# A change to a kernel

A Trainium2 kernel in Tile. Each change is traced through the code before it is run; then its result is given, and at the end why.

## The inputs

From the reference program:

~~~python
kernel_name = 'mk_xattn_ffn_d2_seqx_r4_9ff374'
~~~

The reference program's inputs, by name, type and shape:

~~~text
x: float32 [2, 512, 1024]
ctx_4096: float32 [2, 1024, 1024]
mask_BxSxS2_ff0: float32 [2, 512, 1024]
L0_xattn_x1_scale: float32 [1]
L0_xattn_x1_zp: float32 [1]
L0_xattn_x2_scale: float32 [1]
L0_xattn_x2_zp: float32 [1]
L0_ffn_W: float32 [1024, 1024]
L0_ffn_b: float32 [1024]
L0_ffn_A: float32 [8, 16, 1024]
L0_ffn_B: float32 [8, 1024, 16]
L0_ffn_router_W: float32 [8, 1024]
L0_ffn_router_b: float32 [8]
L1_xattn_wq: float32 [1024, 4096]
L1_xattn_wk: float32 [1024, 1024]
L1_xattn_wv: float32 [1024, 1024]
L1_xattn_wo: float32 [4096, 1024]
L1_ffn_W_up: float32 [1024, 1024]
L1_ffn_gate_w: float32 [4, 1024]
L1_ffn_expert_bias: float32 [4]
L1_ffn_lora_A: float32 [4, 8, 1024]
L1_ffn_lora_B: float32 [4, 1024, 8]
~~~

## The kernel

This version passes the check below.

~~~python
from contextlib import ExitStack
from itertools import chain
import numpy as np
import concourse.bass as bass
import concourse.tile as tile
from concourse import mybir
from concourse._compat import with_exitstack
from concourse.bass import ts
from concourse.masks import make_identity
F32 = mybir.dt.float32
BF16 = mybir.dt.bfloat16
AF = mybir.ActivationFunctionType
ALU = mybir.AluOpType
AX = mybir.AxisListType
P = 128
B, S, D = 2, 512, 1024
S2 = 1024
NH, NKV, DH = 32, 8, 128
GRP = NH // NKV
E0, R0 = 8, 16
E1, R1 = 4, 8
Q_START, Q_END = 179, S - 1
LORA_SCALING = 2.0
EPS = 1e-5
QMAX = 255.0
RND = 12582912.0
QMID = 128.0
NT = S // P
NC = D // P
NKT = S2 // P
HALF = 512
ATT_SCALE = float(np.float32(1.0) / np.sqrt(np.float32(DH)))
@with_exitstack
def decoder_kernel(
    ctx: ExitStack,
    tc: tile.TileContext,
    x_in: bass.AP,
    ctx_in: bass.AP,
    ctxT_in: bass.AP,
    maskT_in: bass.AP,
    qparams: dict,
    w0T: bass.AP,
    b0: bass.AP,
    a0T: bass.AP,
    bl0T: bass.AP,
    r0T: bass.AP,
    rb0: bass.AP,
    wq: bass.AP,
    wk: bass.AP,
    wv: bass.AP,
    wo: bass.AP,
    wupT: bass.AP,
    gaT: bass.AP,
    ebias: bass.AP,
    bl1T: bass.AP,
    cos_in: bass.AP,
    sin_in: bass.AP,
    out: bass.AP,
):
    nc = tc.nc
    const = ctx.enter_context(tc.tile_pool(name="const", bufs=1))
    sb = ctx.enter_context(tc.tile_pool(name="sb", bufs=1))
    ps = ctx.enter_context(tc.tile_pool(name="ps", bufs=2, space=bass.MemoryType.PSUM))
    dr = ctx.enter_context(tc.tile_pool(name="dr", bufs=1, space=bass.MemoryType.DRAM))
    n_tiles = [0]
    def new(shape, tag, bufs, dtype=F32):
        n_tiles[0] += 1
        return sb.tile(list(shape), dtype, tag=tag, name=f"{tag}_{n_tiles[0]}", bufs=bufs)
    def u8(shape, dtype=F32):
        return new(shape, "u8", 14, dtype)
    def u4(shape, dtype=F32):
        return new(shape, "u4", 17, dtype)
    def u2(shape, dtype=F32):
        return new(shape, "u2", 10, dtype)
    def small(shape):
        return new(shape, "small", 16)
    def ps_wide():
        n_tiles[0] += 1
        return ps.tile([P, D], F32, tag="wide", name=f"wide_{n_tiles[0]}", bufs=2)
    def ps_b(shape=(P, HALF), dtype=F32):
        n_tiles[0] += 1
        return ps.tile(list(shape), dtype, tag="b", name=f"b_{n_tiles[0]}", bufs=4)
    def ps_tr():
        return ps_b((P, 4, P))
    def spill(shape, name):
        return dr.tile(list(shape), F32, tag=name, name=name, bufs=1)
    ident = const.tile([P, P], F32, name="ident")
    make_identity(nc, ident)
    eps_t = const.tile([P, 1], F32, name="eps_t")
    nc.gpsimd.memset(eps_t, EPS)
    prefer = const.tile([P, E1], F32, name="prefer")
    for e in range(E1):
        nc.gpsimd.memset(prefer[:, e : e + 1], float(E1 - e))
    sel = const.tile([P, E0], F32, name="sel")
    nc.vector.tensor_reduce(sel, ident.rearrange("p (e r) -> p e r", r=R0), AX.X, ALU.add)
    qp = {}
    for name, ap in qparams.items():
        t = const.tile([P, 1], F32, name=f"qp_{name}")
        nc.gpsimd.dma_start(t, ap.partition_broadcast(P))
        qp[name] = t
    for side in ("x1", "x2"):
        t = const.tile([P, 1], F32, name=f"qp_inv_{side}")
        nc.vector.reciprocal(t, qp[f"{side}_scale"])
        qp[f"{side}_inv"] = t
    c_x1 = const.tile([P, 1], F32, name="c_x1")
    c_x2 = const.tile([P, 1], F32, name="c_x2")
    for c_t, side in ((c_x1, "x1"), (c_x2, "x2")):
        nc.vector.tensor_scalar(c_t, qp[f"{side}_zp"], -1.0, QMID, ALU.mult, ALU.add)
    kc2 = const.tile([P, 1], F32, name="kc2")
    nc.vector.tensor_scalar_mul(kc2, c_x2, float(D))
    s12 = const.tile([P, 1], F32, name="s12")
    nc.vector.tensor_tensor(s12, qp["x1_scale"], qp["x2_scale"], ALU.mult)
    ident_b = const.tile([P, P], BF16, name="ident_b")
    nc.vector.tensor_copy(ident_b, ident)
    ones_b = const.tile([P, P], BF16, name="ones_b")
    nc.vector.memset(ones_b, 1.0)
    rb_t = const.tile([P, E0], F32, name="rb_t")
    nc.gpsimd.dma_start(rb_t, rb0.partition_broadcast(P))
    eb_t = const.tile([P, E1], F32, name="eb_t")
    nc.gpsimd.dma_start(eb_t, ebias.partition_broadcast(P))
    r0_t = const.tile([P, NC, E0], F32, name="r0_t")
    nc.gpsimd.dma_start(r0_t, r0T.rearrange("(c p) e -> p c e", p=P))
    NGA = E1 + E1 * R1
    ga_t = const.tile([P, NC, NGA], F32, name="ga_t")
    nc.gpsimd.dma_start(ga_t, gaT.rearrange("(c p) e -> p c e", p=P))
    cos_t = [const.tile([P, HALF], F32, name="cos_t"), None]
    sin_t = [const.tile([P, HALF], F32, name="sin_t"), None]
    evac = [0]
    def copy_out(dst, src):
        evac[0] += 1
        if evac[0] % 2:
            nc.scalar.copy(dst, src)
        else:
            nc.vector.tensor_copy(dst, src)
    def moments(x_t, mv):
        stats = small([P, 2, 6])
        for i in range(2):
            nc.vector.bn_stats(stats[:, i, :], x_t[:, ts(i, HALF)])
        nc.vector.bn_aggr(mv, stats)
    def scaled(x_t, mean, rstd):
        h = u4([P, D])
        nc.vector.tensor_scalar(h, x_t, mean, rstd, ALU.subtract, ALU.mult)
        return h
    def layernorm(x_t):
        mv = small([P, 2])
        moments(x_t, mv)
        rstd = small([P, 1])
        nc.scalar.activation(rstd, mv[:, 1:2], AF.Sqrt, bias=eps_t)
        nc.vector.reciprocal(rstd, rstd)
        return scaled(x_t, mv[:, 0:1], rstd)
    def all_moments(b):
        mv, ready = small([P, NT, 2]), []
        for t in range(NT):
            moments(rows(b, t), mv[:, t, :])
            yield ready
        rstd = small([P, NT])
        nc.scalar.activation(rstd, mv[:, :, 1], AF.Sqrt, bias=eps_t)
        yield ready
        nc.vector.reciprocal(rstd, rstd)
        ready += [(mv[:, t, 0:1], rstd[:, t : t + 1]) for t in range(NT)]
        yield ready
    def quantized(dst, src, side):
        nc.vector.tensor_scalar(
            src, src, qp[f"{side}_inv"], qp[f"{side}_zp"], ALU.mult, ALU.add
        )
        nc.vector.tensor_scalar(src, src, 0.0, QMAX, ALU.max, ALU.min)
        nc.vector.tensor_scalar(dst, src, RND, RND + QMID, ALU.add, ALU.subtract)
    def transposed(src, dsts):
        tr = ps_wide().rearrange("p (i n) -> p i n", n=P)
        for i in range(NC):
            nc.tensor.transpose(tr[:, i, :], src[:, ts(i, P)], ident)
        nc.scalar.copy(dsts[0], tr[:, 0:4, :])
        nc.vector.tensor_copy(dsts[1], tr[:, 4:8, :])
    def rope(dst, acc, half, scale):
        for _ in rope_steps(dst, acc, half, scale, nc.vector):
            pass
    def rope_steps(dst, acc, half, scale, eng):
        rot = u2([P, HALF])
        nc.scalar.activation(rot[0:64, :], acc[64:128, :], AF.Copy, scale=scale)
        nc.scalar.activation(rot[64:128, :], acc[0:64, :], AF.Copy, scale=scale)
        yield
        nc.vector.scalar_tensor_tensor(
            dst, acc, scale, cos_t[half], ALU.mult, ALU.mult
        )
        eng.tensor_tensor(rot, rot, sin_t[half], ALU.mult)
        eng.tensor_tensor(dst, dst, rot, ALU.add)
    def left_sums(eng, *args):
        return last_of(left_steps(eng, *args))
    def right_sums(eng, *args):
        return last_of(right_steps(eng, *args))
    def last_of(steps):
        for result in steps:
            pass
        return result
    def left_steps(eng, a11, a12, a21, a22, fresh):
        s1 = fresh()
        eng.tensor_tensor(s1, a21, a22, ALU.add)
        yield
        s2 = fresh()
        eng.tensor_tensor(s2, s1, a11, ALU.subtract)
        yield
        eng.tensor_tensor(a21, a11, a21, ALU.subtract)
        yield
        s4 = fresh()
        eng.tensor_tensor(s4, a12, s2, ALU.subtract)
        yield [a11, a12, s4, a22, s1, s2, a21]
    def right_steps(eng, b11, b12, b21, b22, fresh):
        t1 = fresh()
        eng.tensor_tensor(t1, b12, b11, ALU.subtract)
        yield
        t2 = fresh()
        eng.tensor_tensor(t2, b22, t1, ALU.subtract)
        yield
        eng.tensor_tensor(b12, b22, b12, ALU.subtract)
        yield
        t4 = fresh()
        eng.tensor_tensor(t4, b21, t2, ALU.subtract)
        yield [b11, b21, b22, t4, t1, t2, b12]
    def seven(product, emit):
        banks = {}
        for i in (1, 2, 6, 7, 5, 4, 3):
            first = {2: 1, 4: 7, 3: 5}.get(i, i)
            if i == first:
                banks[i] = ps_b()
            acc = banks[first]
            product(i, acc, i == first)
            if i == 1:
                u, c22, c21 = u2([P, HALF]), None, None
                nc.scalar.copy(u, acc)
            elif i == 2:
                emit(0, 0, acc)
            elif i == 6:
                nc.vector.tensor_tensor(u, u, acc, ALU.add)
            elif i == 7:
                c22 = u2([P, HALF])
                nc.vector.tensor_tensor(c22, u, acc, ALU.add)
            elif i == 5:
                nc.vector.tensor_tensor(c22, c22, acc, ALU.add)
                emit(1, 1, c22)
            elif i == 4:
                c21 = u2([P, HALF])
                nc.vector.tensor_tensor(c21, u, acc, ALU.add)
                emit(1, 0, c21)
            else:
                nc.vector.tensor_tensor(u, u, acc, ALU.add)
                emit(0, 1, u)
            yield
    def seven_onto(product, place, order=(1, 6, 2, 7, 5, 4, 3), u_first=False):
        banks = {}
        places = {2: (0, 0), 7: (1, 1), 5: (1, 1), 4: (1, 0), 3: (0, 1)}
        def add(c, what):
            nc.gpsimd.tensor_tensor(c, c, what, ALU.add)
        for i in order:
            first = {2: 1, 4: 7, 3: 5}.get(i, i)
            if i == first:
                banks[i] = ps_b()
            acc = banks[first]
            product(i, acc, i == first)
            if i == 1:
                u = u2([P, HALF])
                nc.scalar.copy(u, acc)
            elif i == 6:
                nc.vector.tensor_tensor(u, u, acc, ALU.add)
                if u_first:
                    for k in (5, 4, 3):
                        add(place(*places[k]), u)
            else:
                c = place(*places[i])
                nc.vector.tensor_tensor(c, c, acc, ALU.add)
                if i != 2 and i != 7 and not u_first:
                    add(c, u)
            yield
    def pair(a, b):
        for _ in range(2):
            next(a)
            yield
            next(b)
            yield
        yield from a
        yield from b
    def weave(main, side, every, skip=0):
        for i, _ in enumerate(main):
            if i >= skip and (i - skip) % every == 0:
                next(side, None)
    def advance(stretches, n):
        for _ in range(n):
            next(stretches)
    def accumulate(acc, pairs, start):
        for k, (lhsT, rhs) in enumerate(pairs):
            nc.tensor.matmul(
                acc,
                lhsT,
                rhs,
                start=start and k == 0,
                stop=k == len(pairs) - 1,
                skip_group_check=True,
            )
    def quad_weights(dram, q):
        raw = []
        for mh in range(2):
            for ch in range(2):
                w = u4([P, 4, 256])
                nc.sync.dma_start(w, dram[q, mh, ch])
                raw.append(w)
        return quad_sums(raw)
    def quad_sums(raw):
        return left_sums(nc.vector, *raw, lambda: u4([P, 4, 256]))
    x = [None] * B
    def rows(b, t):
        return x[b][t // 2][:, t % 2, :]
    def halves():
        return [u8([P, 2, D]) for _ in range(2)]
    kT_d = [[spill([P, S2], f"kT{b}_{g}") for g in range(NKV)] for b in range(B)]
    v_d = [[spill([P, NKT, 256], f"v{b}_{g}") for g in range(NKV // 2)] for b in range(B)]
    x_d = [[spill([P, 2, D], f"x{b}_{i}") for i in range(2)] for b in range(B)]
    q_d = [[spill([P, S], f"q{b}_{hd}") for hd in range(NH)] for b in range(B)]
    wo_d = [{i: spill([P, 2, HALF], f"wo{g}_{i}") for i in (4, 5, 6, 7)} for g in range(NKV)]
    def context_quarter(b, ch, kh, queue):
        t = u8([P, 4, HALF])
        queue.dma_start(
            t,
            ctxT_in[b, ts(ch, 4 * P), ts(kh, HALF)].rearrange("(c p) n -> p c n", p=P),
        )
        return t
    def context_sums(quarters):
        return right_sums(nc.vector, *quarters, lambda: u8([P, 4, HALF]))
    def quantized_product(b):
        x[b] = halves()
        for t in range(NT):
            nc.sync.dma_start(rows(b, t), x_in[b, ts(t, P), :])
        q2 = [u8([P, 4, D], BF16) for _ in range(2)]
        for k in range(NKT):
            c_t = u4([P, D])
            nc.sync.dma_start(c_t, ctx_in[b, ts(k, P), :])
            quantized(q2[k // 4][:, k % 4, :], c_t, "x2")
            if k % 2:
                yield
        x1T = u8([P, NC, S], BF16)
        rsum, l1s = [], []
        def turned(t):
            tr = ps_wide().bitcast(BF16)[:, 0 : NC * P].rearrange("p (c n) -> p c n", c=NC)
            for c in range(NC):
                nc.tensor.transpose(tr[:, c, :], l1s[t][:, ts(c, P)], ident_b)
            copy_out(x1T[:, :, ts(t, P)], tr)
        for t in range(NT):
            h = layernorm(rows(b, t))
            l1 = u2([P, D], BF16)
            quantized(l1, h, "x1")
            r = small([P, 1])
            nc.scalar.activation(h, l1, AF.Copy, accum_out=r)
            nc.vector.tensor_scalar(r, r, c_x2, None, ALU.mult)
            rsum.append(r)
            l1s.append(l1)
            if t > 1:
                turned(t - 2)
            yield
        turned(NT - 2)
        yield
        turned(NT - 1)
        cs = ps_wide()
        for n in range(2):
            for k in range(NKT):
                nc.tensor.matmul(
                    cs[:, ts(n, HALF)],
                    ones_b,
                    q2[k // 4][:, k % 4, ts(n, HALF)],
                    start=(k == 0),
                    stop=(k == NKT - 1),
                )
        csum = u4([P, D])
        nc.vector.tensor_scalar(csum, cs, kc2, c_x1, ALU.add, ALU.mult)
        yield
        for t in range(NT):
            acc = ps_wide()
            for n in range(2):
                for c in range(NC):
                    nc.tensor.matmul(
                        acc[:, ts(n, HALF)],
                        x1T[:, c, ts(t, P)],
                        q2[c // 4][:, c % 4, ts(n, HALF)],
                        start=(c == 0),
                        stop=(c == NC - 1),
                    )
            y = u4([P, D])
            nc.vector.scalar_tensor_tensor(y, acc, rsum[t], csum, ALU.add, ALU.add)
            xs = rows(b, t)
            nc.vector.scalar_tensor_tensor(xs, y, s12, xs, ALU.mult, ALU.add)
            yield
    def keys(b, q, ctx_ops, w):
        def group(m):
            def product(i, acc, start):
                accumulate(
                    acc,
                    [(w[i - 1][:, c, ts(m, P)], ctx_ops[i - 1][:, c, :]) for c in range(4)],
                    start,
                )
            def emit(i, j, src):
                dst = u2([P, HALF]) if (i, j) == (0, 0) else src
                rope(dst, src, j, 1.0)
                nc.sync.dma_start(kT_d[b][4 * q + 2 * i + m][:, ts(j, HALF)], dst)
            return seven(product, emit)
        return group(0), group(1)
    def values(b, q, ctx_ops, w):
        def blocks(kp):
            def product(i, acc, start):
                for n in range(2):
                    accumulate(
                        acc[:, ts(n, 256)],
                        [
                            (ctx_ops[i - 1][:, c, ts(2 * kp + n, P)], w[i - 1][:, c, :])
                            for c in range(4)
                        ],
                        start and n == 0,
                    )
            def emit(i, j, src):
                if (i, j) == (0, 0):
                    dst = u2([P, HALF])
                    nc.scalar.copy(dst, src)
                    src = dst
                nc.sync.dma_start(
                    v_d[b][2 * q + i][:, 4 * j + 2 * kp : 4 * j + 2 * kp + 2, :],
                    src.rearrange("p (k n) -> p k n", k=2),
                )
            return seven(product, emit)
        return blocks(0), blocks(1)
    def transposed_norm(b, places, ready=None):
        h = None
        for t in range(NT + 1):
            ahead = None
            if t < NT:
                ahead = scaled(rows(b, t), *ready[t]) if ready else layernorm(rows(b, t))
            if t:
                transposed(h, [places[j][t - 1] for j in range(2)])
            h = ahead
            yield
    def normed(b, tile, n, ready=None):
        if n == 2:
            hs = [tile([P, 4, S]) for _ in range(2)]
            quarters = [[hs[ch][:, :, ts(th, 256)] for ch in range(2)] for th in range(2)]
        else:
            quarters = [[tile([P, 4, 256]) for _ in range(2)] for _ in range(2)]
        steps = transposed_norm(
            b,
            [[quarters[t // 2][j][:, :, ts(t % 2, P)] for t in range(NT)] for j in range(2)],
            ready,
        )
        return quarters, steps
    def token_sums(quarters, fresh):
        return left_sums(
            nc.vector, quarters[0][0], quarters[0][1], quarters[1][0], quarters[1][1], fresh
        )
    def chunk(quarters, c, t):
        return quarters[t // 2][c // 4][:, c % 4, ts(t % 2, P)]
    def matrix(dram, tile, n):
        parts = []
        for i in range(4 // n):
            quarters = []
            for ch in range(2):
                for nh in range(2):
                    t = tile([P, n, HALF])
                    nc.sync.dma_start(
                        t,
                        dram[4 * P * ch + n * P * i : 4 * P * ch + n * P * (i + 1), ts(nh, HALF)].rearrange(
                            "(c p) n -> p c n", p=P
                        ),
                    )
                    quarters.append(t)
            parts.append(right_sums(nc.vector, *quarters, lambda: tile([P, n, HALF])))
        return lambda i, c: parts[c // n][i - 1][:, c % n, :]
    def linear(b, h_ops, w_ops, tT, bl):
        def blocks(s):
            lora = {2: (0, 0), 4: (1, 0), 5: (1, 1), 3: (2, 1)}
            def product(i, acc, start):
                pairs = [
                    (h_ops[i - 1][:, c, ts(s, P)], w_ops(i, c))
                    for c in range(4)
                ]
                if i in lora:
                    th, nh = lora[i]
                    pairs.append((tT()[th][:, ts(s, P)], bl[:, ts(nh, HALF)]))
                accumulate(acc, pairs, start)
            return seven_onto(
                product,
                lambda i, j: rows(b, 2 * i + s)[:, ts(j, HALF)],
                (1, 2, 6, 7, 5, 4, 3),
                True,
            )
        return pair(blocks(0), blocks(1))
    def split_tokens(tT, diff):
        nc.vector.tensor_tensor(diff, tT[:, 0:256], tT[:, 256:S], ALU.subtract)
        return tT[:, 0:256], tT[:, 256:S], diff
    def routed(b, quarters, a_t, b_t, result):
        for t in range(NT):
            nc.gpsimd.tensor_tensor(rows(b, t), rows(b, t), b_t, ALU.add)
        qm = small([P, 2, NC])
        for j in range(2):
            cs = slice(4 * j, 4 * j + 4)
            nc.vector.tensor_reduce(
                qm[:, 0, cs], quarters[0][j][:, :, Q_START:], AX.X, ALU.add
            )
            nc.vector.tensor_reduce(
                qm[:, 1, cs], quarters[1][j][:, :, : Q_END - 256], AX.X, ALU.add
            )
        nc.vector.tensor_tensor(qm[:, 0, :], qm[:, 0, :], qm[:, 1, :], ALU.add)
        nc.vector.tensor_scalar_mul(qm[:, 0, :], qm[:, 0, :], 1.0 / (Q_END - Q_START))
        yield
        yield
        racc = ps_b()
        for c in range(NC):
            nc.tensor.matmul(
                racc[:, :E0],
                qm[:, 0, c : c + 1].to_broadcast([P, P]),
                r0_t[:, c, :],
                start=(c == 0),
                stop=(c == NC - 1),
            )
        lg = small([P, E0])
        nc.vector.tensor_tensor(lg, racc[:, :E0], rb_t, ALU.add)
        nmx = small([P, 1])
        nc.vector.tensor_reduce(nmx, lg, AX.X, ALU.max, negate=True)
        ssum = small([P, 1])
        nc.scalar.activation(lg, lg, AF.Exp, bias=nmx, accum_out=ssum)
        nc.vector.reciprocal(ssum, ssum)
        nc.vector.tensor_tensor(lg, lg, sel, ALU.mult)
        rt = small([P, 1])
        nc.vector.tensor_reduce(rt, lg, AX.X, ALU.add)
        nc.vector.tensor_scalar(rt, rt, ssum, LORA_SCALING, ALU.mult, ALU.mult)
        yield
        yield
        yield
        tacc = ps_b()
        for th in range(2):
            for c in range(NC):
                nc.tensor.matmul(
                    tacc[:, ts(th, 256)],
                    a_t[:, c, :],
                    quarters[th][c // 4][:, c % 4, :],
                    start=(c == 0),
                    stop=(c == NC - 1),
                )
        tT, diff = u2([P, S]), u2([P, 256])
        nc.vector.tensor_scalar(tT, tacc, rt, None, ALU.mult)
        result[b] = split_tokens(tT, diff)
        yield
    def queries(q, h_ops, w, later=None):
        def head(m):
            def product(i, acc, start):
                accumulate(
                    acc,
                    [(w[i - 1][:, c, ts(m, P)], h_ops[i - 1][:, c, :]) for c in range(4)],
                    start,
                )
            def finish(i, j, src):
                dst = u2([P, HALF]) if (i, j) == (0, 0) else src
                eng = nc.vector if later is None else nc.gpsimd
                yield from rope_steps(dst, src, 0, ATT_SCALE, eng)
                nc.sync.dma_start(q_d[j][4 * q + 2 * i + m], dst)
            def emit(i, j, src):
                steps = finish(i, j, src)
                next(steps)
                if later is None:
                    next(steps, None)
                else:
                    later.append(steps)
            return seven(product, emit)
        return head(0), head(1)
    def output_sums(g):
        raw = []
        for kh in range(2):
            t = u8([P, 2, 2, HALF])
            nc.sync.dma_start(
                t,
                wo[ts(2 * g + kh, 2 * P), :].rearrange("(i p) (j n) -> p j i n", p=P, j=2),
            )
            raw.append(t)
        sums = u8([P, 2, 2, HALF])
        places = iter([sums[:, 0], sums[:, 1], raw[1][:, 0]])
        ops = right_sums(
            nc.vector, raw[0][:, 0], raw[0][:, 1], raw[1][:, 0], raw[1][:, 1], lambda: next(places)
        )
        for i in (4, 5, 6, 7):
            nc.sync.dma_start(wo_d[g][i], ops[i - 1])
    def output_operand(g, i):
        t = u4([P, 2, HALF])
        if i < 4:
            kh, nh = {1: (0, 0), 2: (1, 0), 3: (1, 1)}[i]
            nc.sync.dma_start(
                t,
                wo[ts(2 * g + kh, 2 * P), ts(nh, HALF)].rearrange("(i p) n -> p i n", p=P),
            )
        else:
            nc.sync.dma_start(t, wo_d[g][i])
        return t
    def over_partitions(src, op, negate=False):
        src = src.rearrange("p (q t) -> p t q", t=NT)
        tr = ps_wide()[:, 0:HALF].rearrange("p (t q) -> p t q", t=NT)
        for t in range(NT):
            nc.tensor.transpose(tr[:, t, :], src[:, t, :], ident)
        r = small([P, NT])
        nc.vector.tensor_reduce(r, tr, AX.X, op, negate=negate)
        return r
    def to_row(col):
        n_tiles[0] += 1
        row = dr.tile([S], F32, tag="row", name=f"row_{n_tiles[0]}", bufs=8)
        nc.scalar.dma_start(row.rearrange("(p t) -> p t", t=NT), col)
        return row
    def from_row(row):
        t = u2([P, S])
        nc.scalar.dma_start(t, row.partition_broadcast(P))
        return t
    mask = [None] * 4
    class Head:
        def __init__(self, n, kv, oT):
            self.b, self.hd = n // NH, n % NH
            self.kT, self.v = kv
            self.oT = oT
            self.qT = u2([P, S])
            nc.sync.dma_start(self.qT, q_d[self.b][self.hd])
            self.e = []
        def scores(self, j):
            if j % 2 == 0:
                self.e.append(u8([P, 4, S]))
            sc = ps_wide()
            for n in range(2):
                nc.tensor.matmul(
                    sc[:, ts(n, HALF)],
                    self.kT[:, ts(2 * j + n, P)],
                    self.qT,
                    start=True,
                    stop=True,
                )
            if self.hd == 0:
                mask[j] = u4([P, 2, S])
                nc.sync.dma_start(
                    mask[j],
                    maskT_in[self.b, ts(j, 2 * P), :].rearrange("(k p) q -> p k q", p=P),
                )
            js = slice(2 * (j % 2), 2 * (j % 2) + 2)
            nc.vector.tensor_tensor(
                self.e[j // 2][:, js, :], sc.rearrange("p (k q) -> p k q", k=2), mask[j], ALU.add
            )
        def tree(self):
            e = self.e
            m = self.m = u4([P, 2, S])
            nc.vector.tensor_tensor(m, e[0][:, 0:2, :], e[0][:, 2:4, :], ALU.max)
            yield
            nc.vector.tensor_tensor(m, m, e[1][:, 0:2, :], ALU.max)
            yield
            nc.vector.tensor_tensor(m, m, e[1][:, 2:4, :], ALU.max)
            yield
            nc.vector.tensor_tensor(m[:, 0, :], m[:, 0, :], m[:, 1, :], ALU.max)
            yield
        def turn_maximum(self):
            self.nmx = over_partitions(self.m[:, 0, :], ALU.max, True)
            self.nmx = to_row(self.nmx)
        def turn_sum(self):
            den = over_partitions(self.d[:, 0, :], ALU.add)
            nc.vector.reciprocal(den, den)
            self.den = to_row(den)
        def place_maximum(self):
            self.nmf = ps_b()
            nc.scalar.copy(self.nmf, self.nmx)
        def exponential(self, j):
            e = self.e[j]
            nc.vector.tensor_tensor(
                e, e, self.nmf.unsqueeze(1).to_broadcast([P, 4, S]), ALU.add
            )
            nc.scalar.activation(e, e, AF.Exp)
            if j == 0:
                d = self.d = u4([P, 2, S])
                nc.gpsimd.tensor_tensor(d, e[:, 0:2, :], e[:, 2:4, :], ALU.add)
            else:
                d = self.d
                nc.gpsimd.tensor_tensor(d, d, e[:, 0:2, :], ALU.add)
                nc.gpsimd.tensor_tensor(d, d, e[:, 2:4, :], ALU.add)
                nc.gpsimd.tensor_tensor(d[:, 0, :], d[:, 0, :], d[:, 1, :], ALU.add)
        def attend(self, j):
            if j == 0:
                self.acc = ps_b()
            for k in range(4 * j, 4 * j + 4):
                nc.tensor.matmul(
                    self.acc,
                    self.v[:, k, :],
                    self.e[j][:, k % 4, :],
                    start=(k == 0),
                    stop=(k == NKT - 1),
                )
            if j:
                nc.scalar.copy(self.oT, self.acc)
        def normalize(self):
            nc.gpsimd.tensor_tensor(self.oT, self.oT, self.den, ALU.mult)
    def projection(b, o_ops, w_ops):
        for s in range(2):
            def product(i, acc, start):
                accumulate(
                    acc,
                    [(o_ops[i - 1][:, h, ts(s, P)], w_ops[i][:, h, :]) for h in range(2)],
                    start,
                )
            yield from seven_onto(product, lambda i, j: rows(b, 2 * i + s)[:, ts(j, HALF)])
    def attention(extra):
        total = B * NH
        heads, outs, kv = {}, {}, {}
        stretches = iter(())
        def rotate():
            for rotation in extra["later"]:
                next(rotation, None)
            extra["later"].clear()
        def begin(n):
            if n >= total:
                return
            gg = n // GRP
            if gg not in kv:
                b, g = gg // NKV, gg % NKV
                kT = u4([P, S2])
                nc.sync.dma_start(kT, kT_d[b][g])
                v = u4([P, NKT, DH])
                nc.sync.dma_start(v, v_d[b][g // 2][:, :, ts(g % 2, DH)])
                kv[gg] = kT, v
                outs[gg] = u8([P, GRP, S])
            heads[n] = Head(n, kv[gg], outs[gg][:, n % GRP, :])
        begin(0)
        for n in range(-2, total + GRP + 1):
            new, mid, old = heads.get(n + 2), heads.get(n + 1), heads.get(n)
            begin(n + 3)
            if new:
                for j in range(4):
                    new.scores(j)
            yield
            if n - 1 in heads:
                heads.pop(n - 1).normalize()
            if n == GRP - 1 or n == NH:
                x[n // NH] = halves()
                for t, d in zip(x[n // NH], x_d[n // NH]):
                    nc.sync.dma_start(t, d)
            if GRP <= n <= total and n % GRP == 0:
                oT = outs.pop(n // GRP - 1)
                sums = u8([P, 3, 2, 256])
                places = iter(range(3))
                o_ops = left_sums(
                    nc.gpsimd,
                    oT[:, 0:2, 0:256],
                    oT[:, 2:4, 0:256],
                    oT[:, 0:2, 256:S],
                    oT[:, 2:4, 256:S],
                    lambda: sums[:, next(places)],
                )
                following = n // GRP - 1, o_ops
            tree = new.tree() if new else iter(())
            k = (n - 1) % GRP
            if n > GRP and k == 0:
                gg, o_ops = following
                stretches = projection(gg // NKV, o_ops, dict(w_ops))
            for _ in range(3 + k % 2 if n > GRP else 0):
                next(stretches, None)
                next(tree, None)
            if n > GRP and gg + 1 < B * NKV:
                for i in {2: (1, 6, 2), 3: (7, 5, 4, 3)}.get(k, ()):
                    w_ops[i] = output_operand((gg + 1) % NKV, i)
            for _ in range(extra.pop(n, 0)):
                for _ in range(2):
                    next(tree, None)
                next(extra["products"])
            if n == GRP:
                w_ops = {i: output_operand(0, i) for i in (1, 6, 2, 7, 5, 4, 3)}
            for _ in tree:
                pass
            yield
            if mid:
                mid.place_maximum()
            if old:
                old.turn_sum()
            elif new:
                new.turn_maximum()
            rotate()
            if old:
                old.attend(0)
            if mid:
                mid.exponential(0)
            if old:
                old.den = from_row(old.den)
                if new:
                    new.turn_maximum()
            if mid:
                mid.exponential(1)
            if new:
                new.nmx = from_row(new.nmx)
            if old:
                old.attend(1)
            yield
    def gated(quarters):
        zT, diff = u2([P, S]), u2([P, 256])
        zs = []
        for _ in range(2):
            z2 = u2([P, 2, P])
            nc.gpsimd.memset(z2, 0.0)
            zs += [z2[:, 0], z2[:, 1]]
        yield
        banks = [ps_b((P, 2, 256)) for _ in range(2)]
        for t in range(NT):
            gacc = banks[t % 2][:, t // 2, :]
            for c in range(NC):
                nc.tensor.matmul(
                    gacc[:, :NGA],
                    chunk(quarters, c, t),
                    ga_t[:, c, :],
                    start=(c == 0),
                    stop=(c == NC - 1),
                )
            lg = small([P, E1])
            nc.vector.tensor_tensor(lg, gacc[:, :E1], eb_t, ALU.add)
            mx = small([P, 1])
            nc.vector.tensor_reduce(mx, lg, AX.X, ALU.max)
            nc.vector.tensor_tensor(lg, lg, mx.to_broadcast([P, E1]), ALU.is_equal)
            nc.vector.tensor_tensor(lg, lg, prefer, ALU.mult)
            nc.vector.tensor_reduce(mx, lg, AX.X, ALU.max)
            nc.vector.tensor_tensor(lg, lg, mx.to_broadcast([P, E1]), ALU.is_equal)
            nc.vector.tensor_tensor(
                zs[t][:, : E1 * R1].rearrange("p (e r) -> p e r", r=R1),
                gacc[:, E1:NGA].rearrange("p (e r) -> p e r", r=R1),
                lg.unsqueeze(2).to_broadcast([P, E1, R1]),
                ALU.mult,
            )
            yield
        tr = ps_tr()
        for t, z in enumerate(zs):
            nc.tensor.transpose(tr[:, t, :], z, ident)
        nc.vector.tensor_copy(zT, tr.rearrange("p t n -> p (t n)"))
        yield split_tokens(zT, diff)
    ctx.enter_context(tc.manual_schedule(engines={mybir.EngineType.PE}))
    wk_raw = [[u4([P, 4, 256]) for _ in range(4)] for _ in range(2)]
    ctx_raw = [u8([P, 4, HALF]) for _ in range(4)]
    def load_weight(q, mh, ch):
        nc.sync.dma_start(wk_raw[q][2 * mh + ch], wk[q, mh, ch])
    def load_context(queue, ch, kh, cs):
        queue.dma_start(
            ctx_raw[2 * ch + kh][:, cs, :],
            ctxT_in[0, ts(ch, 4 * P), ts(kh, HALF)].rearrange("(c p) n -> p c n", p=P)[:, cs, :],
        )
    for c in range(4):
        cs = slice(c, c + 1)
        nc.sync.dma_start(wk_raw[0][0][:, cs, :], wk[0, 0, 0][:, cs, :])
        load_context(nc.scalar, 0, 0, cs)
    load_weight(0, 0, 1)
    load_context(nc.scalar, 1, 0, slice(0, 2))
    load_context(nc.sync, 1, 0, slice(2, 4))
    load_weight(1, 0, 0)
    load_weight(1, 0, 1)
    nc.sync.dma_start(cos_t[0], cos_in[:, 0:HALF])
    nc.sync.dma_start(sin_t[0], sin_in[:, 0:HALF])
    for ch in range(2):
        load_weight(0, 1, ch)
        load_context(nc.sync, ch, 1, slice(0, 4))
    late = u4([P, 2, HALF])
    nc.sync.dma_start(late[:, 0, :], cos_in[:, HALF:S2])
    nc.sync.dma_start(late[:, 1, :], sin_in[:, HALF:S2])
    cos_t[1], sin_t[1] = late[:, 0, :], late[:, 1, :]
    for ch in range(2):
        load_weight(1, 1, ch)
    ctx_ops = [ctx_raw[0], ctx_raw[2]] + [None] * 5
    w = [wk_raw[q][0:2] + [None] * 5 for q in range(2)]
    first = [keys(0, q, ctx_ops, w[q]) for q in range(2)]
    with tc.manual_schedule(engines={mybir.EngineType.DVE}):
        rights = right_steps(nc.vector, *ctx_raw, lambda: u8([P, 4, HALF]))
        lefts = left_steps(nc.vector, *wk_raw[0], lambda: u4([P, 4, 256]))
        advance(rights, 2)
        advance(lefts, 2)
        for g in first[0]:
            next(g)
        next(first[0][0])
        next(rights)
        next(lefts)
        next(first[0][1])
        w[0][:] = next(lefts)
        ctx_ops[:] = next(rights)
        for _ in range(2):
            for g in first[1]:
                next(g)
    w[1][:] = quad_sums(wk_raw[1])
    side = chain(quantized_product(0), quantized_product(1))
    for b in range(B):
        if b == 1:
            ctx_raw = [context_quarter(1, ch, kh, nc.scalar) for ch in range(2) for kh in range(2)]
            w = quad_weights(wk, 0)
            ctx_ops = context_sums(ctx_raw)
        for i, stage in enumerate((keys, keys, values, values)):
            if b == 0 and i < 2:
                main = chain(*first[i])
            else:
                main = pair(*stage(b, i % 2, ctx_ops, w))
            weave(main, side, 2, 8 if b == 0 and i == 0 else 0)
            if i < 3 and (b, i) != (0, 0):
                w = quad_weights((wk, wv)[(i + 1) // 2], (i + 1) % 2)
            if i == 1 and b == 1:
                for _ in side:
                    pass
                ab_t = u8([P, 2, D])
                a_t, b_t = ab_t[:, 0].rearrange("p (c m) -> p c m", c=NC), ab_t[:, 1]
                nc.sync.dma_start(a_t, a0T.rearrange("(c p) m -> p c m", p=P))
                nc.gpsimd.dma_start(b_t, b0.partition_broadcast(P))
                tT = [None] * B
                hs, steps = normed(0, u8, 2)
                side = chain(steps, routed(0, hs, a_t, b_t, tT))
    for _ in side:
        pass
    def eights():
        places = (t[:, 2 * i : 2 * i + 2, :] for t in (u8([P, 4, S]), u8([P, 4, S])) for i in range(2))
        return lambda: next(places).rearrange("p c (i n) -> p (c i) n", i=2)
    hb = [[], []]
    def query_norm(b):
        hb[b] = [u8([P, 4, S]) for _ in range(2)]
        return transposed_norm(
            b, [[hb[b][j][:, :, ts(t, P)] for t in range(NT)] for j in range(2)]
        )
    bl_t = u8([P, D])
    nc.sync.dma_start(bl_t, bl0T)
    w_ops = matrix(w0T, u4, 2)
    for b in range(B):
        main = linear(b, token_sums(hs, eights()), w_ops, lambda: tT[b], bl_t)
        if b == 0:
            hs, steps = normed(1, u8, 2)
            side = chain(steps, routed(1, hs, a_t, b_t, tT))
        else:
            side = query_norm(0)
        weave(main, side, 1 + b, 3)
        for _ in side:
            pass
    def put_away(b):
        for t, d in zip(x[b], x_d[b]):
            nc.sync.dma_start(d, t)
    put_away(0)
    w = [quad_weights(wq, 0), quad_weights(wq, 1)]
    side = query_norm(1)
    h_ops = [hb[0][0], hb[0][1]] + [None] * 5
    early = [head for q in range(2) for head in queries(q, h_ops, w[q])]
    for _ in range(2):
        for head in early:
            next(head)
            next(side, None)
    put_away(1)
    h_ops[:] = right_sums(
        nc.vector, hb[0][0], hb[1][0], hb[0][1], hb[1][1], lambda: u8([P, 4, HALF])
    )
    later = []
    for q in range(NH // 4):
        heads = (
            early[2 * q : 2 * q + 2]
            if q < 2
            else queries(q, h_ops, w, later if q == NH // 4 - 1 else None)
        )
        main = chain(*heads) if q < 2 else pair(*heads)
        for g in ((0,), (1,), (2,), (3,), (4,), (5,), (6, 7), ())[q]:
            output_sums(g)
        if q < NH // 4 - 1:
            for _ in main:
                pass
            if q > 0:
                w = quad_weights(wq, q + 1)
    extra = {-2: 3, -1: 3, 0: 2, 1: 2, 2: 2, 3: 1, 4: 1}
    steps = attention({**extra, "products": main, "later": later})
    stats = all_moments(0)
    last = {"zT": [None] * B, "w": [None] * 7, "h": [None] * 7}
    def turn_away():
        last["ready"] = next(stats)
        put_away(0)
        hs = [u8([P, 4, S]) for _ in range(2)]
        last["hs"] = [[hs[ch][:, :, ts(th, 256)] for ch in range(2)] for th in range(2)]
    def fetch_half(i):
        last["rows"] = u8([P, 2, D])
        nc.sync.dma_start(last["rows"], x_d[0][i])
    def scale_row(t):
        mean, rstd = last["ready"][t]
        r = last["rows"][:, t % 2, :]
        nc.vector.tensor_scalar(r, r, mean, rstd, ALU.subtract, ALU.mult)
    def turn_row(t):
        transposed(
            last["rows"][:, t % 2, :],
            [last["hs"][t // 2][j][:, :, ts(t % 2, P)] for j in range(2)],
        )
    def fetch_weight(i, ch, nh):
        t = last["w"][i - 1] = u8([P, 4, HALF])
        nc.sync.dma_start(
            t,
            wupT[ts(ch, 4 * P), ts(nh, HALF)].rearrange("(c p) n -> p c n", p=P),
        )
    def fetch_rows():
        x[0] = halves()
        for t, d in zip(x[0], x_d[0]):
            nc.sync.dma_start(t, d)
    def begin_map():
        hs = last["hs"]
        last["h"][:2] = hs[0]
        last["gates"] = gated(hs)
        next(last["gates"])
    hooks = {(42, 0): [lambda: next(stats)], (42, 1): [turn_away]}
    for t in range(NT):
        hooks[(38 + t, 1)] = [lambda: next(stats)]
    for i in range(2):
        n = 44 + 4 * i
        hooks[(n, 2)] = [lambda i=i: fetch_half(i)]
        hooks[(n + 1, 1)] = [lambda i=i: scale_row(2 * i)]
        hooks[(n + 2, 1)] = [lambda i=i: turn_row(2 * i), lambda i=i: scale_row(2 * i + 1)]
        hooks[(n + 3, 1)] = [lambda i=i: turn_row(2 * i + 1)]
    hooks[(61, 2)] = [
        lambda: fetch_weight(1, 0, 0),
        lambda: fetch_weight(2, 1, 0),
        fetch_rows,
        begin_map,
    ]
    hooks[(62, 1)] = [lambda: advance(last["gates"], 4)]
    hooks[(62, 2)] = [
        lambda: fetch_weight(7, 0, 1),
        lambda: fetch_weight(3, 1, 1),
    ]
    with tc.manual_schedule(
        engines={
            mybir.EngineType.DVE,
            mybir.EngineType.Activation,
            mybir.EngineType.Pool,
        }
    ):
        for i in range(3 * (B * NH + 2)):
            next(steps)
            n, phase = divmod(i, 3)
            for act in hooks.get((n - 2, phase), ()):
                act()
            if (n - 2, phase) == (63, 1):
                zTs = [next(last["gates"]), None]
                h_ops, parts = last["h"], last["w"]
                w_ops = lambda i, c: parts[i - 1][:, c, :]
                bl_t = u4([P, D])
                nc.sync.dma_start(bl_t, bl1T)
                main = linear(0, h_ops, w_ops, lambda: zTs[0], bl_t)
                advance(main, 2)
    h_ops[:] = token_sums(last["hs"], lambda: u4([P, 4, 256]))
    for _ in range(2):
        next(steps)
    parts[:] = right_sums(
        nc.vector, parts[0], parts[6], parts[1], parts[2], lambda: u8([P, 4, HALF])
    )
    advance(main, 5)
    for _ in steps:
        pass
    hs, norms = normed(1, u4, 4)
    gates = gated(hs)
    def turned_and_gated():
        next(norms)
        next(gates)
        yield
        next(norms)
        yield
        for _ in range(3):
            next(norms)
            next(gates)
            yield
        next(gates)
        yield
    side = turned_and_gated()
    weave(main, side, 1)
    for _ in side:
        pass
    for t in range(NT):
        nc.sync.dma_start(out[0, ts(t, P), :], rows(0, t))
    main = linear(1, token_sums(hs, lambda: u4([P, 4, 256])), w_ops, lambda: zTs[1], bl_t)
    advance(main, 2)
    zTs[1] = next(gates)
    for _ in main:
        pass
    for t in (0, 2, 3):
        nc.sync.dma_start(out[1, ts(t, P), :], rows(1, t))
    for i in range(2):
        nc.sync.dma_start(out[1, ts(1, P), ts(i, HALF)], rows(1, 1)[:, ts(i, HALF)])
def rope_tables():
    inv = (1.0 / np.float32(10000.0) ** (np.arange(0, DH, 2, dtype=np.float32) / DH)).astype(
        np.float32
    )
    ang = np.arange(S2, dtype=np.float32)[None, :] * inv[:, None]
    cos, sin = np.cos(ang), np.sin(ang)
    return (
        np.ascontiguousarray(np.concatenate([cos, cos]), np.float32),
        np.ascontiguousarray(np.concatenate([-sin, sin]), np.float32),
    )
def kernel(**inputs):
    import concourse.bacc as bacc
    from concourse.bass_utils import run_bass_kernel_spmd
    a = {k: np.asarray(v) for k, v in inputs.items()}
    cos, sin = rope_tables()
    lora1 = np.zeros((P, D), np.float32)
    lora1[: E1 * R1] = a["L1_ffn_lora_B"].transpose(0, 2, 1).reshape(E1 * R1, D)
    def by_quad(w):
        n = w.shape[1] // HALF
        return w.reshape(2, 4, P, n, 2, HALF // 2).transpose(3, 4, 0, 2, 1, 5)
    given = {
        "x_in": a["x"],
        "ctx_in": a["ctx_4096"],
        "ctxT_in": a["ctx_4096"].transpose(0, 2, 1),
        "maskT_in": a["mask_BxSxS2_ff0"].transpose(0, 2, 1),
        "x1_scale": a["L0_xattn_x1_scale"],
        "x1_zp": a["L0_xattn_x1_zp"],
        "x2_scale": a["L0_xattn_x2_scale"],
        "x2_zp": a["L0_xattn_x2_zp"],
        "w0T": a["L0_ffn_W"].T,
        "b0": a["L0_ffn_b"],
        "a0T": a["L0_ffn_A"].reshape(E0 * R0, D).T,
        "bl0T": a["L0_ffn_B"].transpose(0, 2, 1).reshape(E0 * R0, D),
        "r0T": a["L0_ffn_router_W"].T,
        "rb0": a["L0_ffn_router_b"],
        "wq": by_quad(a["L1_xattn_wq"]),
        "wk": by_quad(a["L1_xattn_wk"]),
        "wv": by_quad(a["L1_xattn_wv"]),
        "wo": a["L1_xattn_wo"],
        "wupT": a["L1_ffn_W_up"].T,
        "gaT": np.concatenate(
            [a["L1_ffn_gate_w"].T, a["L1_ffn_lora_A"].reshape(E1 * R1, D).T], axis=1
        ),
        "ebias": a["L1_ffn_expert_bias"],
        "bl1T": lora1,
        "cos_in": cos,
        "sin_in": sin,
    }
    nc = bacc.Bacc("TRN2", target_bir_lowering=False, num_devices=1)
    arrays, aps = {}, {}
    for name, arr in given.items():
        arr = np.ascontiguousarray(arr)
        arrays[f"in_{name}_dram"] = arr
        aps[name] = nc.dram_tensor(
            f"in_{name}_dram", arr.shape, mybir.dt.from_np(arr.dtype), kind="ExternalInput"
        ).ap()
    qparams = {k: aps.pop(k) for k in ("x1_scale", "x1_zp", "x2_scale", "x2_zp")}
    y = nc.dram_tensor("out_0_dram", (B, S, D), F32, kind="ExternalOutput").ap()
    with tile.TileContext(nc) as tc:
        decoder_kernel(tc, qparams=qparams, out=y, **aps)
    r = run_bass_kernel_spmd(nc, [arrays], core_ids=[0])
    return r.results[0]["out_0_dram"]
~~~

## The check

Each version is built for the chip and then run in the instruction-level simulator with its race detector on. The run must end, and the outputs must be finite and agree with the reference within bounds. A version can fail by a data race, a semaphore race, a deadlock, NaN or inf, wrong values, a read of memory that it has not written, or a refusal by the build. The simulator fills memory that was never written with NaN and refuses most reads of bytes that still belong to an earlier tile. Tile gives a tile its slot at its first write; tiles of one tag take their slots in the order in which the code first writes them, while other ready work may be reordered; a deadlock over slots is found when the kernel is built. The race detector takes semaphore waits and drains, with what follows from them, as order. Queue order serves between TensorE's matmuls and transposes, except in the row-tile case below; on another engine it does not order a compute instruction's write after an earlier compute instruction's read, whatever the distance. It also counts as data races, when nothing orders them, two engines on one PSUM bank and 32-partition quadrant, reads included; two matmuls from different row tiles of one tiling mode into one bank and quadrant; and two Pool instructions in which different Q7 cores both read or both write the same 16 partitions, the cores being counted from each operand's start partition. A wait on an engine's compute instruction covers its earlier compute instructions. Most reads of SBUF or PSUM bytes last written under another tensor's name are refused, padding included.

## Change 1, to the kernel above

~~~diff
--- before.py
+++ after.py
@@ -469,7 +469,7 @@
         return lambda i, c: parts[c // n][i - 1][:, c % n, :]
     def linear(b, h_ops, w_ops, tT, bl):
         def blocks(s):
-            lora = {2: (0, 0), 4: (1, 0), 5: (1, 1), 3: (2, 1)}
+            lora = {} if tT is None else {2: (0, 0), 4: (1, 0), 5: (1, 1), 3: (2, 1)}
             def product(i, acc, start):
                 pairs = [
                     (h_ops[i - 1][:, c, ts(s, P)], w_ops(i, c))
@@ -789,24 +789,30 @@
                 old.attend(1)
             yield
     def gated(quarters):
-        zT, diff = u2([P, S]), u2([P, 256])
-        zs = []
-        for _ in range(2):
-            z2 = u2([P, 2, P])
-            nc.gpsimd.memset(z2, 0.0)
-            zs += [z2[:, 0], z2[:, 1]]
-        yield
-        banks = [ps_b((P, 2, 256)) for _ in range(2)]
-        for t in range(NT):
-            gacc = banks[t % 2][:, t // 2, :]
+        zT = u2([P, S])
+        zs = [z[:, i] for z in (u2([P, 2, P]), u2([P, 2, P])) for i in range(2)]
+        acc, sums = ps_b(), u2([P, S])
+        nc.gpsimd.memset(sums, 0.0)
+        parts = [slice(64 * i, 64 * i + NGA) for i in range(2)]
+        for th in range(2):
             for c in range(NC):
                 nc.tensor.matmul(
-                    gacc[:, :NGA],
-                    chunk(quarters, c, t),
+                    acc[parts[c % 2], ts(th, 256)],
                     ga_t[:, c, :],
-                    start=(c == 0),
-                    stop=(c == NC - 1),
-                )
+                    quarters[th][c // 4][:, c % 4, :],
+                    start=(c < 2),
+                    stop=(c >= NC - 2),
+                )
+            for part in parts:
+                nc.scalar.copy(sums[part, ts(th, 256)], acc[part, ts(th, 256)])
+            yield
+        tr, both = ps_tr(), u2([P, NT, NGA])
+        for t in range(NT):
+            nc.tensor.transpose(tr[:, t, :], sums[:, ts(t, P)], ident)
+        nc.vector.tensor_copy(both, tr[:, :, parts[0]])
+        nc.vector.tensor_tensor(both, both, tr[:, :, parts[1]], ALU.add)
+        for t in range(NT):
+            gacc = both[:, t, :]
             lg = small([P, E1])
             nc.vector.tensor_tensor(lg, gacc[:, :E1], eb_t, ALU.add)
             mx = small([P, 1])
@@ -815,18 +821,35 @@
             nc.vector.tensor_tensor(lg, lg, prefer, ALU.mult)
             nc.vector.tensor_reduce(mx, lg, AX.X, ALU.max)
             nc.vector.tensor_tensor(lg, lg, mx.to_broadcast([P, E1]), ALU.is_equal)
-            nc.vector.tensor_tensor(
-                zs[t][:, : E1 * R1].rearrange("p (e r) -> p e r", r=R1),
-                gacc[:, E1:NGA].rearrange("p (e r) -> p e r", r=R1),
-                lg.unsqueeze(2).to_broadcast([P, E1, R1]),
-                ALU.mult,
-            )
-            yield
+            for k in range(4):
+                nc.vector.tensor_tensor(
+                    zs[t][:, ts(k, E1 * R1)].rearrange("p (e r) -> p e r", r=R1),
+                    gacc[:, E1:NGA].rearrange("p (e r) -> p e r", r=R1),
+                    lg.unsqueeze(2).to_broadcast([P, E1, R1]),
+                    ALU.mult,
+                )
+        yield
         tr = ps_tr()
         for t, z in enumerate(zs):
             nc.tensor.transpose(tr[:, t, :], z, ident)
         nc.vector.tensor_copy(zT, tr.rearrange("p t n -> p (t n)"))
-        yield split_tokens(zT, diff)
+        yield zT
+    def add_lora(b, zT, bl):
+        K = E1 * R1
+        for i in range(2):
+            accs = [ps_wide() for _ in range(2)]
+            for k in range(4):
+                j, nh = k // 2, k % 2
+                nc.tensor.matmul(
+                    accs[j][:, ts(nh, HALF)],
+                    zT[ts(k, K), ts(2 * i + j, P)],
+                    bl[ts(k, K), ts(nh, HALF)],
+                    start=True,
+                    stop=True,
+                )
+            for j in range(2):
+                xs = rows(b, 2 * i + j)
+                nc.vector.tensor_tensor(xs, xs, accs[j], ALU.add)
     ctx.enter_context(tc.manual_schedule(engines={mybir.EngineType.PE}))
     wk_raw = [[u4([P, 4, 256]) for _ in range(4)] for _ in range(2)]
     ctx_raw = [u8([P, 4, HALF]) for _ in range(4)]
@@ -991,7 +1014,6 @@
         hs = last["hs"]
         last["h"][:2] = hs[0]
         last["gates"] = gated(hs)
-        next(last["gates"])
     hooks = {(42, 0): [lambda: next(stats)], (42, 1): [turn_away]}
     for t in range(NT):
         hooks[(38 + t, 1)] = [lambda: next(stats)]
@@ -1007,7 +1029,7 @@
         fetch_rows,
         begin_map,
     ]
-    hooks[(62, 1)] = [lambda: advance(last["gates"], 4)]
+    hooks[(62, 1)] = [lambda: advance(last["gates"], 3)]
     hooks[(62, 2)] = [
         lambda: fetch_weight(7, 0, 1),
         lambda: fetch_weight(3, 1, 1),
@@ -1025,12 +1047,13 @@
             for act in hooks.get((n - 2, phase), ()):
                 act()
             if (n - 2, phase) == (63, 1):
-                zTs = [next(last["gates"]), None]
+                zT = next(last["gates"])
                 h_ops, parts = last["h"], last["w"]
                 w_ops = lambda i, c: parts[i - 1][:, c, :]
                 bl_t = u4([P, D])
-                nc.sync.dma_start(bl_t, bl1T)
-                main = linear(0, h_ops, w_ops, lambda: zTs[0], bl_t)
+                for k in range(4):
+                    nc.sync.dma_start(bl_t[ts(k, E1 * R1), :], bl1T[: E1 * R1, :])
+                main = linear(0, h_ops, w_ops, None, None)
                 advance(main, 2)
     h_ops[:] = token_sums(last["hs"], lambda: u4([P, 4, 256]))
     for _ in range(2):
@@ -1041,15 +1064,15 @@
     advance(main, 5)
     for _ in steps:
         pass
+    add_lora(0, zT, bl_t)
     hs, norms = normed(1, u4, 4)
     gates = gated(hs)
     def turned_and_gated():
         next(norms)
-        next(gates)
-        yield
-        next(norms)
-        yield
-        for _ in range(3):
+        yield
+        for _ in range(2):
+            next(norms)
+            yield
             next(norms)
             next(gates)
             yield
@@ -1061,9 +1084,11 @@
         pass
     for t in range(NT):
         nc.sync.dma_start(out[0, ts(t, P), :], rows(0, t))
-    main = linear(1, token_sums(hs, lambda: u4([P, 4, 256])), w_ops, lambda: zTs[1], bl_t)
+    main = linear(1, token_sums(hs, lambda: u4([P, 4, 256])), w_ops, None, None)
     advance(main, 2)
-    zTs[1] = next(gates)
+    zT = next(gates)
+    advance(main, 2)
+    add_lora(1, zT, bl_t)
     for _ in main:
         pass
     for t in (0, 2, 3):
~~~

### Trace

1. Hunks in order.
- `linear`: `lora` is empty when `tT is None`; the first-layer calls keep their LoRA pairs.
- `gated`, first part: `diff` and the `z2` memsets go. New tiles are `acc` and `tr` (tag b), `sums` and `both` (u2). The gate matmul swaps operands and writes partitions 0:36 and 64:100. ScalarE copies, four transposes, a copy and an add follow.
- `gated`, second part: z is written four times across 128 columns; the generator yields `zT`. New `add_lora` uses two `ps_wide` tiles and four K=32 matmuls per trip.
- `begin_map` loses `next`; hook (62,1) advances 3.
- (63,1): `bl_t` is loaded by four DMAs of 32 partitions; `linear` gets None.
- Tail: two `add_lora` calls, and a new pattern in `turned_and_gated`.

2. Yield counts. `gated` now yields after th=0, after th=1, after the t loop, then `zT`: four in all. Batch 0: three at (62,1), the fourth at (63,1). Batch 1: `norms` has NT+1 = 5 yields and gets 1 + 2×2 = 5 calls. `gates` gets two in the loop, one after, and `zT = next(gates)` is the fourth. Trips 0, 1, 2 of `transposed_norm` transpose rows none, 0, 1, so quarters[0] is complete at the first `next(gates)`. Trips 3 and 4 transpose rows 2 and 3 before th=1. The counts agree.

3. Accumulation in `acc`. NGA = 4 + 32 = 36. Even c writes partitions 0:36 (quadrants 0, 1); odd c writes 64:100 (quadrants 2, 3). The Trainium skill, "PSUM — Partial Sum Buffer", states that a first matmul clears the written bits of the whole bank on the quadrants it writes, leaves the data, and that groups in different quadrants are independent. c=0 starts quadrants 0–1, c=1 starts 2–3, c=2..7 accumulate, c=6 and 7 stop. Does th=1 spoil th=0? Its starts clear bits over columns 0:256 too, but those groups are finished and the data stays. The th=0 copies precede the th=1 matmuls in the code, and Tile serialises two engines on one bank. All eight matmuls contract over partitions 0:128, so they share one row tile. The output starts at 0 or 64, both legal column positions.

4. `sums`. The memset covers [128, 512] before the copies, so partitions 36:64 and 100:128 hold zero when `nc.tensor.transpose(tr[:, t, :], sums[:, ts(t, P)], ident)` reads all 128. The GpSimd operand is SBUF. Copy source and destination start on the same partition. Column th×256 + n is token th×256 + n, so `ts(t, P)` is row block t.

5. `both`. After the transpose, tr[:, t, 0:36] and tr[:, t, 64:100] hold the even and odd partial sums. `tensor_copy` writes all of `both`; the add has one PSUM input only. Their sum covers all eight chunks, as before up to fp32 ordering.

6. `zs` without the memset. k = 0..3 writes columns 0:32, 32:64, 64:96, 96:128 of every `zs[t]`, so each [128, 2, 128] tile is fully written before the transposes. `zT` then holds the same 32 rows at partitions 0, 32, 64, 96. `bl_t` gets `bl1T[:32]` at the same four places by DMA, all 128 partitions, disjoint destinations.

7. `add_lora` banks. i=0: k=0 writes accs[0] columns 0:512 from rows 0:32 with tokens 0:128; k=1 writes accs[0] 512:1024 from rows 32:64; k=2 and k=3 write accs[1] from rows 64:96 and 96:128 with tokens 128:256. A wide tile is 4 KiB, two banks, so four row tiles write four banks. i=1 reuses the two slots. Could slot reuse put another row tile on a bank? Each matmul of i=1 waits for its slot's release, which depends on the VectorE add, which waited on the matmuls of i=0. Later full-array users of the wide tag wait in the same way. The Trainium skill, "TensorE: Matmul & The Clock Gate", lists tile positions 0/32/64/96 and requires the row position to match the operands' start; lhsT and rhs both start at 32k. The same page carries a note that quadrant 3 of the bus table is "not supported"; it concerns column groups, and k=3 uses row group 3 with 128 output partitions. How the builder treats a start partition of 96 is not in the printed lines.

8. Values and timing. Each output block gets z·B once per column half: rows 2i+j, halves nh. `linear` only adds into `rows`, so the order of the adds is free. Is `rows(0, ·)` complete? `x[0]` is refetched at (61,2), and its norm came from `x_d`. For batch 1, `add_lora(1, …)` follows `norms`, whose layernorm reads of `rows(1, t)` precede it in the code, and all of `steps` ended earlier. No LoRA scaling factor stood in the old `gated`, none is lost. `linear` with None never reaches `tT()`.

9. Tag b slots (4), batch 0. At (62,1): head 62 has no accumulator yet; `nmf` of head 62 was read out in step 61, whose `old.attend(1)` released head 61's `acc`. Projection banks are each read before their yield but banks 1, 7, 5 stay open until products 2, 4, 3. At n=62, k=1: n=61 ran 3 products (1, 6, 2), n=62 runs 4 (7, 5, 4, 3), so none is open. The old code took two banks here; the new one takes `acc`, then `tr`, both released within the hook. Demand is no higher.

10. Tag b, batch 1. After `advance(main, 5)`, 7 yields of `pair` are done: a1, b1, a2, b2, a6, a7, a5. The weave runs a4 (side 1), a3 (side 2), b6 (side 3: th=0, `acc` opens), b7 (side 4), b5 (side 5: th=1, `acc` read out), b4 (side 6: `tr`), b3. The peak is b7, b5, `acc`, then b5 with `tr`: three live. The final `tr` comes with a1 and b1 open: three. `advance(main, 2)` closes both before `add_lora`.

11. Wide slots. `add_lora(0)` runs after all attention steps. Two tiles are needed and both earlier holders have readers earlier in the code. The VectorE adds wait on their matmuls into `accs` and on earlier work on `rows`.

12. Tag u2 (10 slots). At (62,1) the old code held two `z2`, with `zT` and `diff` written later. The new holds `sums` and `both`, then `both` and two z tiles, `sums` being released after the transposes: three at most, one more for a short time, and `diff` is gone. Attention holds `nmx` of head 63 being read, `den` of head 61 already normalised in phase 1, and the projection's `u` finished. With no new heads, `qT` tiles are released. At (63,1) `zT` lives until `add_lora(0)`, beside two `u` tiles, one more `u` and one `den`: about five. `both` is 576 bytes, inside the slot. `bl_t` is one u4 tile as before. The `small` use is unchanged.

13. Removed waits. The `z2` memsets carried only write-before-write edges; the `sums` memset replaces them with a tracked edge to the ScalarE copies, in code order inside the manual schedule.

14. Weighing. No race, unwritten read, count mismatch or slot cycle follows from the printed lines. The riskiest new access is the set of four row-tiled matmuls in `add_lora`, closed by `accs[j][:, ts(nh, HALF)]`, which gives each row tile its own bank. The remaining risk is a refusal of the operands at partition 96 or of the interleaved groups in `acc`, which the printed lines do not establish. The version is expected to pass.

Verdict before the run: it passes the check (chance of passing: 66 in 100).

### Result

The version passed the check.

## Why change 1 passed

A near version failed with a data race:

~~~text
PsumBankConflict: PSUM bank conflict (core 0): PE WRITE(b_2307_9879) and the earlier PE WRITE(b_2307_9879) both use PSUM bank 2, partitions 0-31, and nothing orders them: the earlier instruction is PE instruction #3839 and engine PE is only synchronized with PE instructions through #3830. PSUM collision: two Tensor Engine matmuls from different row tiles (stationary operands at SBUF partitions 0 and 64, tiling mode 64x128) write the same PSUM bank quadrant (partitions 0-127 and 0-127) without ordering. The PE array runs different row tiles of one tiling mode concurrently; on trn2 this is NRT error 1004 (PSUM_COLLISION) at 4 or more fp32 columns per matmul and silently wrong sums at 1-2 colum [cut]
~~~

From that version to this one:

~~~diff
--- before.py
+++ after.py
@@ -793,4 +793,5 @@
         zs = [z[:, i] for z in (u2([P, 2, P]), u2([P, 2, P])) for i in range(2)]
         acc, sums = ps_b(), u2([P, S])
+        nc.gpsimd.memset(sums, 0.0)
         parts = [slice(64 * i, 64 * i + NGA) for i in range(2)]
         for th in range(2):
@@ -806,16 +807,11 @@
                 nc.scalar.copy(sums[part, ts(th, 256)], acc[part, ts(th, 256)])
             yield
-        turned = ps_b((P, NT, P))
+        tr, both = ps_tr(), u2([P, NT, NGA])
         for t in range(NT):
-            for i, part in enumerate(parts):
-                nc.tensor.matmul(
-                    turned[:, t, :NGA],
-                    sums[part, ts(t, P)],
-                    ident[part, part],
-                    start=(i == 0),
-                    stop=(i == 1),
-                )
+            nc.tensor.transpose(tr[:, t, :], sums[:, ts(t, P)], ident)
+        nc.vector.tensor_copy(both, tr[:, :, parts[0]])
+        nc.vector.tensor_tensor(both, both, tr[:, :, parts[1]], ALU.add)
         for t in range(NT):
-            gacc = turned[:, t, :]
+            gacc = both[:, t, :]
             lg = small([P, E1])
             nc.vector.tensor_tensor(lg, gacc[:, :E1], eb_t, ALU.add)
~~~

The fragile place is the merge of the two gate partial sums, which `parts` leaves at partitions 0:36 and 64:100 of `sums`. The near version merged them with two matmuls per row block, `sums[part, ts(t, P)]` against `ident[part, part]`, both into `turned[:, t, :NGA]`. Their stationary operands start at partitions 0 and 64, as the message says: two row tiles writing one bank (likely `turned`, printed as `b_2307_9879`), with only queue order between them. The deciding rule stands in the message and in the Trainium skill, "PSUM — Partial Sum Buffer": different row tiles of one tiling mode may not write one bank and quadrant unsynchronised.

This version turns all 128 partitions at once with `nc.tensor.transpose(tr[:, t, :], sums[:, ts(t, P)], ident)`, so no second row tile exists, and adds the halves on VectorE in `both`, with one PSUM input. That read includes partitions 36:64 and 100:128 (28 each), which only `nc.gpsimd.memset(sums, 0.0)` writes; removing it is not run.

Row tiles do remain in `add_lora`, starting at 0, 32, 64 and 96, but `accs[j][:, ts(nh, HALF)]` gives each its own 2 KiB bank, and the second trip waits for the slots' release. The chip is not run.

The trace in hindsight. The forecast was right; steps 4, 5 and 7 decided it. Step 9 holds in "n=61 ran 3 products (1, 6, 2), n=62 runs 4 (7, 5, 4, 3)": that is the order for s=0, at n=61 (k=0) and n=62 (k=1); its claim that the new code takes "`acc`, then `tr`, both released within the hook" holds too. Step 13 is false in "carried only write-before-write edges": columns 32:128 of each old z block were written by the memset alone and read by `nc.tensor.transpose(tr[:, t, :], z, ident)`, so the memsets also fed those reads; nothing is lost, because the new code writes these columns on VectorE, as step 6 says. Step 7 left the operand start at partition 96 to unprinted builder lines, and step 12 rested on an estimate ("about five"). The pass settles, for the build and simulator only, the doubts over partition 96, the interleaved groups in `acc` and the slots.

To carry over. When a change adds matmuls whose stationary operands cover only part of the partitions and start at different ones, list each one's PSUM bank and quadrant, and check that no two row tiles of one tiling mode share one without a wait or an explicit drain. When a full-height transpose replaces them, check who writes every partition it reads.
